# A change to a kernel

A Trainium2 kernel in raw Bass. Each change is traced through the code before it is run; then its result is given, and at the end why.

## The inputs

From the reference program:

~~~python
kernel_name = 'mk_gps_d2_gnn_r16_dc8b11'
~~~

The reference program's inputs, by name, type and shape:

~~~text
x: float32 [6250, 256]
src: int32 [106250]
dst: int32 [106250]
edge_attr_4: float32 [106250, 4]
edge_attr_8: float32 [106250, 8]
node_vec1: float32 [6250, 1]
L0_gnn_W: float32 [256, 256]
L0_gnn_att_src: float32 [4, 64]
L0_gnn_att_dst: float32 [4, 64]
L0_gnn_bias: float32 [256]
L0_mix_w_qkv: float32 [256, 768]
L0_mix_b_qkv: float32 [768]
L0_mix_kln_g: float32 [32]
L0_mix_kln_b: float32 [32]
L0_mix_vln_g: float32 [32]
L0_mix_vln_b: float32 [32]
L0_mix_w1: float32 [256, 256]
L0_mix_b1: float32 [256]
L0_mix_w2: float32 [256, 256]
L0_mix_b2: float32 [256]
L0_ffn_Wr: float32 [256, 8]
L0_ffn_br: float32 [8]
L0_ffn_W1: float32 [8, 256, 512]
L0_ffn_b1: float32 [8, 512]
L0_ffn_W2: float32 [8, 512, 256]
L0_ffn_b2: float32 [8, 256]
L0_ffn_gamma: float32 [256]
L0_ffn_beta: float32 [256]
L1_gnn_sc_w0: float32 [64, 64]
L1_gnn_sc_w1: float32 [64, 64]
L1_gnn_lin1_w0: float32 [64, 64]
L1_gnn_lin1_w1: float32 [64, 64]
L1_gnn_fc_w1: float32 [8, 64]
L1_gnn_fc_w2: float32 [64, 256]
L1_gnn_lin2_w00: float32 [64, 64]
L1_gnn_lin2_w01: float32 [64, 64]
L1_gnn_lin2_w10: float32 [64, 64]
L1_gnn_lin2_w11: float32 [64, 64]
L1_mix_Wqkv: float32 [1536, 256]
L1_mix_Wout: float32 [256, 512]
L1_mix_bout: float32 [256]
L1_ffn_attention_mask: float32 [8, 1, 1, 256]
L1_ffn_wr: float32 [256, 1]
L1_ffn_br: float32 [1]
L1_ffn_w1: float32 [256, 1024]
L1_ffn_b1: float32 [1024]
L1_ffn_w2: float32 [1024, 256]
L1_ffn_b2: float32 [256]
~~~

## The kernel

This version passes the check below. Parts that the changes do not touch are left out, as marked.

~~~python
from contextlib import ExitStack, contextmanager
import concourse.bass as bass
from concourse import mybir
F32 = mybir.dt.float32
I32 = mybir.dt.int32
BF16 = mybir.dt.bfloat16
U32 = mybir.dt.uint32
U16 = mybir.dt.uint16
ALU = mybir.AluOpType
ACT = mybir.ActivationFunctionType
AX = mybir.AxisListType
N = 6250
# ... lines 13 to 19 left out
GT = 5
GE = P * GT
FULL = E // GE
GROUPS = FULL + 1
TAIL = (E - FULL * GE) // GT
ETILES = GROUPS * GT
SLOTS = 6
AHEAD = 3
W = 64
NPAD = N + W
NB = 2
# ... lines 31 to 33 left out
SUB, W1, ST = 3, 32, 2
T1 = SUB * ST
GE1 = P * T1
FULL1 = E // GE1
GROUPS1 = FULL1 + 1
REPEATED = GROUPS1 * GE1 - E
QB1 = -(-GROUPS1 // NB)
SLOTS1 = QB1 * NB
PER = 5
LAST = PER * CHUNKS
# ... lines 44 to 72 left out
def blocks(eng, body):
    for u in range(SLOTS):
        body(u, u, u, u, None)
    with eng.Fori(1, CHUNKS + 1) as k:
        for r in range(SLOTS):
            body(k * SLOTS + r, r, SLOTS, SLOTS * CHUNKS + SLOTS - 1, k)
    for u in range(SLOTS * (CHUNKS + 1), GROUPS):
        body(u, u % SLOTS, u, u, None)
def turns(eng, body):
    m = 2 * PER
    for g in range(m):
        body(g, g, g, g, g // PER)
    with eng.Fori(1, LAST // m) as k:
        for r in range(m):
            body(k * m + r, r, m, LAST // m * m - 1, k * 2 + r // PER)
    for g in range(LAST // m * m, GROUPS1):
        body(g, g % m, g, g, g // PER)
def hold(eng, sem, value):
    eng.wait_ge(sem, value)
    eng.nop(nofuse=True)
def clear(pool, sems):
    numbers = sorted(s.num for s in sems)
# ... lines 95 to 107 left out
def ln_apply(nc, v, xn, x, mv, rn, tiles=2):
# ... lines 109 to 111 left out
    for t in range(tiles):
        last = nc.vector.tensor_scalar(xn[:, t, :], x[:, t, :], rn[:, t, 0:1], rn[:, t, 1:2], ALU.mult, ALU.add)
    return last
def front0(env, acc, den, iota, adst_all):
# ... lines 116 to 120 left out
    with ExitStack() as ctx:
        sb = lambda n, s, d=F32: ctx.enter_context(nc.sbuf_tensor("f0_" + n, s, d))
        pb = lambda n, s: ctx.enter_context(nc.psum_tensor("f0_" + n, s, F32))
# ... lines 124 to 139 left out
        grow, sp_ = sb("grow", [1, GROUPS]), sb("sp", [1, GROUPS])
        gdiag, dstT = sb("gdiag", [QB, 2, NB, QB]), sb("dstT", [P, ETILES])
        parts, rest = sb("parts", [R, 10, 3, H0], BF16), sb("rest", [R, 2, 10, H0])
        zpad = sb("zpad", [W, 3 * H0], BF16)
# ... lines 144 to 152 left out
        with nc.Block() as block:
# ... lines 154 to 205 left out
            def _(pool):
                nc.gpsimd.memset(mhalf[:, :], -0.5)
                nc.gpsimd.memset(zpad[:, :], 0.0).then_inc(s_zp, 1)
                nc.gpsimd.iota(iotaI[:, :], pattern=[[1, W]], base=0, channel_multiplier=0)
# ... lines 210 to 231 left out
            def _(v):
# ... lines 233 to 244 left out
                def floats():
                    nc.vector.memset(dstT[:, FULL * GT:ETILES], -1.0)
                    v.wait_ge(s_c, 1)
                    nc.vector.tensor_copy(iota, iotaI[:, :])
# ... lines 249 to 260 left out
                def relative():
# ... lines 262 to 264 left out
                    nc.vector.tensor_copy(grow[:, :], pR[0:1, 0:GROUPS])
                    nc.vector.tensor_copy(baseI[:, 0:GROUPS], pR[0:1, 0:GROUPS])
                    v.drain()
                    nc.vector.tensor_tensor(out=sp_[:, :], in0=pR[0:1, GROUPS:2 * GROUPS], in1=grow[:, :], op=ALU.subtract)
                    v.drain()
                    nc.vector.tensor_reduce(spanI[:, :], sp_[:, :], AX.X, ALU.max)
                    nc.vector.tensor_tensor(out=dstRel[:, 0:ETILES].rearrange("p (g j) -> p g j", j=GT),
                                            in0=dstT[:, :].rearrange("p (g j) -> p g j", j=GT),
                                            in1=pR[:, 0:GROUPS].unsqueeze(2).broadcast_to([P, GROUPS, GT]), op=ALU.subtract)
# ... lines 274 to 353 left out
            def _(pe):
# ... lines 355 to 366 left out
                        if lo >= 1:
                            pe.wait_ge(s_hrow, 2 * u + t - 1)
                        for k in range(2):
                            last = nc.tensor.matmul(pH[0:R, t, 0:C + 8], xnT[:, s % 4, k, t * R:t * R + R], wga[:, k, :],
                                                    start=k == 0, stop=k == 1)
                        last.then_inc(s_h, 1)
                def ranges():
                    pe.wait_ge(s_mm, 1)
                    for i in range(2):
                        to = pR[:, GROUPS * i:GROUPS * i + GROUPS]
                        nc.tensor.matmul(to[:, 0:FULL], ones[0:QB, :], gdiag[:, i, :, :].rearrange("q b n -> q (b n)"),
                                         start=True, stop=True)
                        last = nc.tensor.matmul(to[:, FULL:GROUPS], ones[0:1, :], gmt[:, i:i + 1], start=True, stop=True)
                    last.then_inc(s_row, 1)
                def step(u, s, lo, hi):
                    if lo == 7:
                        ranges()
                    transposes(u, s % 2, lo)
                    if lo == 1:
                        pe.wait_ge(s_wga, 1)
                    if lo >= 1:
                        products(u - 1, (s - 1) % 4, lo - 1)
                    if lo == CHUNKS - 1:
                        products(u, s, lo)
                chunks_unrolled(pe, step)
def window_loop(env, iotaW, one_pass, dma_sems, sems, width, groups, tiles, bases):
    nc, baseI, spanI = env["nc"], env["baseI"], env["spanI"]
    span = nc.values_load(spanI[0:1, 0:1], min_val=0, max_val=N - 1)
    with nc.Fori(0, span + 1, width):
        one_pass()
        with nc.Block() as block:
            @block.vector
            def _(v):
                nc.vector.tensor_scalar(iotaW, iotaW, float(width), None, ALU.add)
                nc.vector.tensor_scalar(baseI[:, 0:bases], baseI[:, 0:bases], float(width), float(N), ALU.add, ALU.min)
                v.drain()
            @block.gpsimd
            def _(pool):
                m = len(dma_sems)
                nc.gpsimd.inc_swdge_sem(dma_sems, [-(-(groups - i) // m) * tiles * 16 for i in range(m)], mode="sub")
                clear(pool, sems)
def one_hots(nc, env, iota, out, g):
    return nc.vector.tensor_tensor(
        out=out, in0=iota.unsqueeze(1).broadcast_to([P, GT, W]),
        in1=env["dstRel"][:, bass.ds(g * GT, GT)].unsqueeze(2).broadcast_to([P, GT, W]), op=ALU.is_equal)
def component_columns(t, k, h):
    n = 2 * k + h
    return t[:, 0:64] if n == 0 else t[:, 63 + n:252 + n + 1:3]
def edges0(env, acc, den, pI, adst_all):
    nc, a, sem, ident, ones = (env[k] for k in ("nc", "a", "sem", "ident", "ones"))
    srcI, baseI, g0, g0b = env["srcI"], env["baseI"], env["g0"], env["g0b"]
    pself = env["pself"]
    HD = 32
    LATE = SLOTS * (CHUNKS + 1)
    KEYS = [LATE + i for i in (2, 3, 6, 7, 8, 9)]
    with ExitStack() as ctx:
        sb = lambda n, s, d=F32: ctx.enter_context(nc.sbuf_tensor("e0_" + n, s, d))
        pb = lambda n, s: ctx.enter_context(nc.psum_tensor("e0_" + n, s, F32))
        ix = sb("ix", [P, SLOTS, GT], I32)
        rows = sb("rows", [P, SLOTS, GT, TAB0])
        dw = sb("dw", [W, SLOTS, 3 * H0], BF16)
        oh = sb("oh", [P, SLOTS, GT, W])
        ohT = sb("ohT", [W, 2, GT, P], BF16)
        ee = sb("ee", [P, 6, GT, H0])
        lg = sb("lg", [P, GT, H0])
        p = sb("p", [P, 3, GT, D0])
        ohp = sb("ohp", [P, 3, GT, H0, W])
# ... lines 434 to 444 left out
        iota = pI[:, 0:W]
        eq = pI[:, W:W + GT * W].rearrange("p (j n) -> p j n", n=W)
        s_gat = env["s_rows"]
        s_dw = [sem(f"e0_dw{i}") for i in range(SLOTS)]
# ... lines 449 to 473 left out
        blank = sb("blank", [8 * T1, T1 // 2 * P])
# ... lines 475 to 479 left out
        def one_pass():
            with nc.Block() as block:
                @block.gpsimd
                def _(pool):
                    def step(g, s, lo, hi, k):
                        if lo < SLOTS:
                            at = srcI[:, g * GT:(g + 1) * GT]
                        else:
                            at = ix[:, s, :]
                            hold(pool, s_ix, g - SLOTS + 1)
                        for j in range(GT):
                            nc.gpsimd.indirect_dma_start(
                                out=rows[:, s, j, :], out_offset=None, in_=env["tab0"],
                                in_offset=bass.IndirectOffsetOnAxis(ap=at[:, j:j + 1], axis=0))\
                              .then_inc(s_gat[s], 16)
                    blocks(pool, step)
                @block.sync
                def _(sp):
# ... lines 498 to 525 left out
                    def edge_mlp():
                        sp.wait_ge(s_zd, 16)
                        for j in range(T1):
# ... lines 529 to 553 left out
                    def ahead(lo, hi):
                        if lo == SLOTS - 1:
# ... lines 556 to 565 left out
                        if lo == GROUPS - 1:
# ... lines 567 to 569 left out
                            sp.wait_ge(s_ew, 16 * (T1 + 8 + 7))
                    def step(g, s, lo, hi, k):
# ... lines 572 to 574 left out
                        if lo >= SLOTS:
                            sp.wait_ge(s_E, g - SLOTS + 1)
                        sp.dma_start(dw[:, s, :], env["dst_tab"][bass.ds(base, W), :]).then_inc(s_dw[s], 16)
# ... lines 578 to 583 left out
                def _(act):
                    def stage(g, s, lo):
                        if lo >= SLOTS:
                            hold(act, s_acc, g - SLOTS + 1)
                            nc.scalar.copy(ix[:, s, :], srcI[:, bass.ds(g * GT, GT)]).then_inc(s_ix, 1)
                    def turn(g, s, lo):
# ... lines 590 to 592 left out
                        nc.scalar.copy(ohT[:, s % 2, :, :],
                                       pT[0:W, 0:P * GT].rearrange("p (j e) -> p j e", e=P))\
# ... lines 595 to 604 left out
                    def step(g, s, lo, hi, k):
# ... lines 606 to 612 left out
                        if hi <= GROUPS - 3:
                            turn(g + 2, (s + 2) % SLOTS, lo + 2)
# ... lines 615 to 622 left out
                        if hi <= GROUPS - 4:
                            stage(g + 3, (s + 3) % SLOTS, lo + 3)
# ... lines 625 to 632 left out
                        if lo == SLOTS - 1:
# ... lines 634 to 637 left out
                def _(v):
# ... lines 639 to 682 left out
                    def hots(g, s, lo):
                        if lo >= SLOTS:
                            v.wait_ge(s_acc, g - SLOTS + 1)
                        one_hots(nc, env, iota, oh[:, s, :, :], g).then_inc(s_oh, 1)
                    def add(g, s):
                        base = v.value_load(baseI[0:1, bass.ds(g, 1)], min_val=0, max_val=N)
                        v.wait_ge(s_acc, g + 1)
                        for q in range(2):
                            w = acc[D0 * q:D0 * (q + 1), :, bass.ds(base, W)]
                            part = pU[D0 * q:D0 * (q + 1), s % 2, 0:4 * W].rearrange("p (k h n) -> p k h n", k=2, h=2)
                            nc.vector.tensor_tensor(out=w, in0=w, in1=part[:, :, q, :], op=ALU.add)
                        w = den[:, bass.ds(base, W)]
                        nc.vector.tensor_tensor(out=w, in0=w, in1=pU[0:H0, s % 2, 4 * W:5 * W], op=ALU.add).then_inc(s_add, 1)
                    def exponents(g, s, lo):
                        v.wait_ge(s_gat[s], (g // SLOTS + 1) * 16 * GT)
# ... lines 698 to 717 left out
                    def weighted(g, s, lo):
                        v.wait_ge(s_p, g + 1)
                        v.wait_ge(s_eq, g + 1)
                        nc.vector.tensor_tensor(
                            out=ohp[:, s % 3, :, :, :], in0=eq.unsqueeze(2).broadcast_to([P, GT, H0, W]),
                            in1=p[:, s % 3, :, 0:H0].unsqueeze(3).broadcast_to([P, GT, H0, W]), op=ALU.mult)\
# ... lines 724 to 773 left out
                    def step(g, s, lo, hi, k):
# ... lines 775 to 784 left out
                        if hi <= GROUPS - 3:
                            hots(g + 2, (s + 2) % SLOTS, lo + 2)
                        if lo >= 1:
                            if lo >= 2:
                                v.wait_ge(s_ohp, g - 1)
                            one_hots(nc, env, iota, eq, g - 1).then_inc(s_eq, 1)
# ... lines 791 to 793 left out
                        if lo >= 1:
                            weighted(g - 1, (s - 1) % SLOTS, lo - 1)
# ... lines 796 to 826 left out
                        if lo == GROUPS - 1:
                            v.wait_ge(s_ohp, g)
                            one_hots(nc, env, iota, eq, g).then_inc(s_eq, 1)
# ... lines 830 to 836 left out
                def _(pe):
                    def turn(g, s, lo):
# ... lines 839 to 841 left out
                        for j in range(GT):
                            last = nc.tensor.transpose(pT[0:W, P * j:P * (j + 1)], oh[:, s, j, :], ident[:, :])
                        last.then_inc(s_T, 1)
                    def logits(g, s, lo):
                        pe.wait_ge(s_ohT, g + 1)
                        pe.wait_ge(s_dw[s], (g // SLOTS + 1) * 16)
# ... lines 848 to 853 left out
                    def sums(g, s, lo):
# ... lines 855 to 857 left out
                        for j in range(GT):
                            for k in range(2):
                                nc.tensor.matmul(pU[:, s % 2, 2 * W * k:2 * W * (k + 1)], rows[:, s, j, 128 * k:128 * k + 128],
                                                 ohp[:, s % 3, j, 2 * k:2 * k + 2, :], start=j + k == 0, stop=j == GT - 1,
                                                 skip_group_check=True)
                        for j in range(GT):
                            last = nc.tensor.matmul(pU[0:D0, s % 2, 4 * W:5 * W], p[:, s % 3, j, :], oh[:, s, j, :],
# ... lines 865 to 935 left out
                    def step(g, s, lo, hi, k):
# ... lines 937 to 954 left out
                        if hi <= GROUPS - 3:
                            turn(g + 2, (s + 2) % SLOTS, lo + 2)
                        if lo >= 2:
                            sums(g - 2, (s - 2) % SLOTS, lo - 2)
                        if hi <= GROUPS - 2:
                            logits(g + 1, (s + 1) % SLOTS, lo + 1)
                        if lo == SLOTS - 1:
                            pe.wait_ge(s_wq, 1)
                            nc.tensor.matmul(pKV[0:R, :], ones[0:1, 0:R], wkv[0:1, 2, :], start=True, stop=True)\
                              .then_inc(s_bp, 1)
                        if k is not None and s == 0:
                            gram(k, 1, 0)
                            pe.wait_ge(s_xk, 16 * k)
                            pe.wait_ge(s_pb, 2 * k - 1)
                            products(0)
                        if k is not None and s == 3:
                            gram(k, 0, 1)
                            pe.wait_ge(s_pb, 2 * k)
                            products(1)
                        if lo == LATE:
                            gram(CHUNKS + 1, 1, 0)
                        if LATE <= lo <= LATE + 5:
                            fold(lo - LATE)
                        if lo == hi and lo in KEYS:
                            key_weights(KEYS.index(lo))
                        if lo == GROUPS - 1:
                            sums(g - 1, (s - 1) % SLOTS, lo - 1)
                            sums(g, s, lo)
                    blocks(pe, step)
        window_loop(env, iota, one_pass, s_gat,
                    s_dw + [s_ix, s_oh, s_eq, s_T, s_ohT, s_E, s_lg, s_ed, s_p, s_ohp, s_acc, s_add,
                            s_xk, s_kv, s_sq, s_ss, s_sd, s_kvn, s_ks, s_qw, s_wq, s_bp, s_kvb, s_pb,
                            s_am, s_amT, s_am1, s_amr, s_amrc, s_amb, s_gb,
                            s_blank, s_zd, s_ew, s_kw, s_wo, s_t1, s_tc1, s_ld, s_fw] + s_td1 + list(s_f.values()),
                    W, GROUPS, GT, GROUPS)
def row_bc(ap, parts):
    return ap.rearrange("(o n) -> o n", o=1).broadcast_to([parts, ap.shape[0]])
def first_inputs(env):
    a, b = env["wk1"], env["wkv0"]
    return [tuple(t[0:n, i:i + 2 * w].rearrange("p (t c) -> p t c", t=2) for t, n, i, w in (
        (a, R, C * 2 * s, C), ((a, b)[s], R, 4 * C * (1 - s), TAB0), ((a, b)[s], 128, (4 * C) * (1 - s) + 2 * TAB0, CH)))
        for s in range(2)]
def back0(env, acc, den):
    nc, a, sem, ident, ones, stats = (env[k] for k in ("nc", "a", "sem", "ident", "ones", "stats"))
    cv = env["chunk_view"]
    g0, g0b, pself = env["g0"], env["g0b"], env["pself"]
    x_v, tab_v, x1_v = cv(env["x_in"]), cv(env["tab0"]), cv(env["x_d"][0])
    with ExitStack() as ctx:
        sb = lambda n, s, d=F32: ctx.enter_context(nc.sbuf_tensor("b0_" + n, s, d))
        pb = lambda n, s: ctx.enter_context(nc.psum_tensor("b0_" + n, s, F32))
        w2, crow = env["b0_w2"], env["b0_crow"]
        inputs_of = first_inputs(env) + [(sb(f"xt{i}", [R, 2, C]), sb(f"ht{i}", [R, 2, TAB0]), sb(f"xnT{i}", [128, 2, CH]))
                                         for i in (2, 3)]
        xt, ht, xnT = zip(*inputs_of)
        us = sb("us", [128, 2, 2, CH])
        ds_ = sb("ds", [H0, 2, CH])
        warm = sb("warm", [1, 1])
        gT = sb("gT", [128, 2, 2, CH])
        dn = sb("dn", [R, 2, H0])
# ... lines 1014 to 1286 left out
def ffn0(env, z):
# ... lines 1288 to 1291 left out
    with ExitStack() as ctx:
        sb = lambda n, s, d=F32: ctx.enter_context(nc.sbuf_tensor("m_" + n, s, d))
        pb = lambda n, s: ctx.enter_context(nc.psum_tensor("m_" + n, s, F32))
# ... lines 1295 to 1317 left out
        gm = sb("gm", [QB1, 2, NB, SUB])
# ... lines 1319 to 1323 left out
        dstT, dstI, gB = part(P, SLOTS1 * T1), part(P, SLOTS1 * T1).bitcast(I32), part(P, SLOTS1 * SUB)
        grow, sp_ = part(1, 2 * SLOTS1 * SUB).rearrange("o (i g) -> o i g", i=2), part(1, SLOTS1 * SUB)
# ... lines 1326 to 1346 left out
        with nc.Block() as block:
            @block.sync
            def _(sp):
# ... lines 1350 to 1360 left out
                def ranges():
                    sp.wait_ge(s_mm, 1)
                    for i in range(2):
                        sp.dma_start(gd[i, :].rearrange("(b q s) -> q b s", q=QB1, s=SUB), gm[:, i, :, :]).then_inc(s_gd, 16)
                def ranges_back():
                    sp.wait_ge(s_gd, 32)
                    sp.dma_start(grow[:, :, :], gd.rearrange("(o i) g -> o i g", o=1)).then_inc(s_row, 16)
                    sp.dma_start(gB[:, :], gd[0:1, :].broadcast_to([P, SLOTS1 * SUB])).then_inc(s_row, 16)
# ... lines 1369 to 1403 left out
                def step(u, s, lo, hi):
# ... lines 1405 to 1407 left out
                    if lo == 0:
# ... lines 1409 to 1413 left out
                        sp.dma_start(srcI[:, 0:SLOTS1 * T1], a["src_tiles1"]).then_inc(s_src, 16)
# ... lines 1415 to 1477 left out
            def _(pool):
# ... lines 1479 to 1482 left out
                nc.gpsimd.tensor_copy(env["iotaW"][:, :], env["iotaI"][:, :])
# ... lines 1484 to 1496 left out
            def _(v):
# ... lines 1498 to 1536 left out
                for i, op in enumerate((ALU.min, ALU.max)):
                    for b in range(NB):
                        nc.vector.tensor_reduce(gm[:, i, b, :], stf[:, b, :].rearrange("q (s e) -> q s e", s=SUB), AX.X, op)
                v.drain().then_inc(s_mm, 1)
                def relative():
# ... lines 1542 to 1544 left out
                    nc.vector.tensor_tensor(out=dstRel[:, 0:SLOTS1 * T1].rearrange("p (g j) -> p g j", j=ST),
                                            in0=dstT[:, :].rearrange("p (g j) -> p g j", j=ST),
                                            in1=gB[:, :].unsqueeze(2).broadcast_to([P, SLOTS1 * SUB, ST]), op=ALU.subtract)
# ... lines 1548 to 1550 left out
                    nc.vector.memset(dstRel[:, FULL1 * T1:FULL1 * T1 + whole * ST], -1.0)
                    nc.vector.memset(dstRel[0:part, FULL1 * T1 + whole * ST:FULL1 * T1 + whole * ST + ST], -1.0)
# ... lines 1553 to 1698 left out
def edges1(env, z):
    nc, a, sem, ident = (env[k] for k in ("nc", "a", "sem", "ident"))
    srcI, baseI = env["srcI"], env["baseI"]
    PAIRS = T1 // 2
    QW = SUB * W1
    HID = 512
    with ExitStack() as ctx:
        sb = lambda n, s, d=F32: ctx.enter_context(nc.sbuf_tensor("e1_" + n, s, d))
        pb = lambda n, s: ctx.enter_context(nc.psum_tensor("e1_" + n, s, F32))
        ix = sb("ix", [P, PER, T1], I32)
        rows = sb("rows", [P, PER, T1, C])
        es = sb("es", [P, PER, T1, 8])
        ea = sb("ea", [P, PER, T1, 4])
        esT = sb("esT", [8 * T1, 2, P])
        w1, w2 = env["e1_w1"], env["e1_w2"]
        hT = sb("hT", [128, 2, PAIRS, P])
        oh = sb("oh", [P, 2, T1, 4, W1])
        msg = sb("msg", [P, 2, T1, 8, 64])
        us = sb("us", [QW, 512])
        wkv = sb("wkv", [128, 2, 2 * HID])
        xk = env["m_gam"][:, :, 0:CH]
        kc, vc = (env[n][:, :].rearrange("p (i c) -> p i c", i=2) for n in ("keys", "values"))
        small = env["pself"][:, :, :].rearrange("p t h -> p (t h)")
        ssk, ssv, ab, sd, ri = (small[:, TILES + 16 * i:TILES + 16 * i + 16].rearrange("p (t h) -> p t h", t=2) for i in range(5))
        ta = small[:, TILES + 80:TILES + 88]
        pH = pb("pH", [128, 512])
        pT = pH[0:8 * T1, P * PAIRS:P * (PAIRS + 1)]
        pW, pU, pKV, pS = pb("pW", [P, 4, 512]), pb("pU", [128, 512]), pb("pKV", [128, 512]), pb("pS", [128, 512])
        iota = pW[:, 3, C:C + W1]
        eq = pW[:, 3, C + W1:C + W1 + T1 * W1].rearrange("p (j n) -> p j n", n=W1)
        woT = wkv[:, 0, :].rearrange("p (g c) -> p g c", g=4)
        wq = wkv[:, 1, :].rearrange("p (g c) -> p g c", g=4)
        dT = vc[:, 0, :].rearrange("p (g d) -> p g d", g=4)
        m1 = kc[:, :, :].rearrange("p i c -> p (i c)").rearrange("p (g c) -> p g c", g=4)
        s_gat = env["s_rows"][0:PER]
        s_es = [sem(f"e1_es{i}") for i in range(PER)]
        s_ix, s_T, s_esT, s_F, s_h, s_W, s_msg, s_eq, s_oh, s_acc, s_us, s_flip, s_add = (
            sem("e1_" + n) for n in ("ix", "T", "esT", "F", "silu", "W", "msg", "equal", "oh", "acc", "copied", "flip",
                                     "added"))
        s_wk, s_xk, s_kv, s_read, s_ab, s_sd, s_ri, s_vs, s_gram, s_cp = (
            sem("k1_" + n) for n in ("weights", "x", "products", "read", "squares", "deviations", "scales", "scaled",
                                     "gram", "kept"))
        s_wf, s_dT, s_M, s_m1, s_G, s_wl = (sem("g1_" + n) for n in ("weights", "masked", "M", "m1", "G", "later"))
        es_v, ea_v = (a[n][0:FULL1 * GE1].rearrange("(g s p j) f -> g p s (j f)", s=SUB, j=ST, p=P)
                      for n in ("edge_attr_8", "edge_attr_4"))
        es_t, ea_t = (a[n][E - GE1:E].rearrange("(s p j) f -> p s (j f)", j=ST, p=P) for n in ("edge_attr_8", "edge_attr_4"))
        def region(i):
            n = 2 * (i % 2)
            return pW[:, n:n + 2, C * (i // 2):C * (i // 2) + C]
        def in_chunks(hi):
            return hi < LAST
        def behind_chunk(lo):
            return PER <= lo < LAST + PER
        def one_pass():
            with nc.Block() as block:
# ... lines 1754 to 1765 stand in the diff
                              .then_inc(s_gat[r % PER], 16)
                    turns(pool, step)
                @block.sync
                def _(sp):
                    def chunk(c):
                        sp.dma_start(xk[:, :, :], env["xnT_d"][2][:, :, bass.ds(c * CH, CH)]).then_inc(s_xk, 16)
                    def step(g, r, lo, hi, c):
                        s = r % PER
                        if lo >= PER:
                            sp.wait_ge(s_T, g - PER + 1)
                            sp.wait_ge(s_oh, g - PER + 1)
                        e8, e4 = (es_t, ea_t) if lo == GROUPS1 - 1 else (es_v[g], ea_v[g])
                        sp.dma_start(es[:, s, :, :].rearrange("p (s j) f -> p s (j f)", j=ST), e8).then_inc(s_es[s], 16)
                        sp.dma_start(ea[:, s, :, :].rearrange("p (s j) f -> p s (j f)", j=ST), e4).then_inc(s_es[s], 16)
                        if lo == 1:
                            chunk(0)
                            sp.dma_start(wkv[:, :, :], env["wkv1_d"]).then_inc(s_wk, 16)
                        if in_chunks(hi) and lo >= PER and s == 3:
                            sp.wait_ge(s_kv, 4 * c)
                            chunk(c)
                        if lo == LAST + 1:
                            sp.wait_ge(s_kv, 4 * CHUNKS)
                            sp.dma_start(woT, env["woT1_d"]).then_inc(s_wf, 16)
                            sp.dma_start(wq, a["L1_mix_Wqkv"].rearrange("(i p) k -> p i k", p=128)[:, 0:4, :])\
                              .then_inc(s_wf, 16)
                            sp.dma_start(env["b1_wr"], a["L1_ffn_wr"].rearrange("k o -> o k").broadcast_to([R, C]))\
                              .then_inc(s_wl, 16)
                        if lo == GROUPS1 - 1:
# ... lines 1794 to 1800 left out
                def _(act):
                    def stage(g, s, lo):
                        if lo >= PER:
                            hold(act, s_msg, PAIRS * (g - PER + 1))
                            nc.scalar.copy(ix[:, s, :], srcI[:, bass.ds(g * T1, T1)]).then_inc(s_ix, 1)
# ... lines 1806 to 1822 left out
                    def squares(c, n, lo):
                        t, b = n // 2, n % 2
                        if lo >= PER:
# ... lines 1826 to 1843 left out
                    def step(g, r, lo, hi, c):
                        q = r % PER
# ... lines 1846 to 1849 left out
                        if hi <= GROUPS1 - 4:
                            stage(g + 3, (q + 3) % PER, lo + 3)
                        if hi <= GROUPS1 - 2:
# ... lines 1853 to 1857 left out
                        if hi <= GROUPS1 - 2:
# ... lines 1859 to 1874 left out
                        if lo == GROUPS1 - 1:
# ... lines 1876 to 1879 left out
                def _(v):
                    def base_of(g, i):
                        return v.value_load(baseI[0:1, bass.ds(g * SUB + i, 1)], min_val=0, max_val=N)
                    def add(g, lo, i, base):
                        if i == 0:
                            v.wait_ge(s_flip, g + 1)
                        if lo >= 1 or i >= 1:
                            v.wait_ge(s_add, SUB * g + i)
                        w = z[:, :, bass.ds(base, W1)]
                        part = pU[:, 0:4 * QW].rearrange("p (k n) -> p k n", k=4)[:, :, W1 * i:W1 * (i + 1)]
# ... lines 1890 to 1894 left out
                        nc.vector.scalar_tensor_tensor(out=ab[:, t, :], in0=ssv[:, t, :], scalar=64.0 * EPS, in1=ta[:, :],
                                                       op0=ALU.add, op1=ALU.mult).then_inc(s_ab, 1)
                    def inverse(c, t):
                        v.wait_ge(s_sd, 2 * c + t + 1)
                        nc.vector.reciprocal(ri[:, t, :], sd[:, t, :]).then_inc(s_ri, 1)
                    def step(g, r, lo, hi, c):
                        q, s = r % PER, r % 2
                        if lo == 0:
                            nc.vector.tensor_copy(iota, env["iotaW"][:, 0:W1])
                            v.drain()
                        if lo >= 1:
                            v.wait_ge(s_oh, g)
                        nc.vector.tensor_tensor(
                            out=eq, in0=iota.unsqueeze(1).broadcast_to([P, T1, W1]),
                            in1=env["dstRel"][:, bass.ds(g * T1, T1)].unsqueeze(2).broadcast_to([P, T1, W1]),
                            op=ALU.is_equal).then_inc(s_eq, 1)
                        if lo >= 2:
                            v.wait_ge(s_acc, g - 1)
                        v.wait_ge(s_es[q], (c + 1) * 32)
                        v.wait_ge(s_eq, g + 1)
                        nc.vector.tensor_tensor(
                            out=oh[:, s, :, :, :], in0=eq.unsqueeze(2).broadcast_to([P, T1, 4, W1]),
                            in1=ea[:, q, :, :].unsqueeze(3).broadcast_to([P, T1, 4, W1]), op=ALU.mult).then_inc(s_oh, 1)
                        bases = []
                        v.wait_ge(s_gat[q], (c + 1) * 16 * T1)
                        for i in range(PAIRS):
                            if lo >= 1:
                                bases.append(base_of(g - 1, i))
                            js = slice(2 * i, 2 * i + 2)
                            v.wait_ge(s_W, g * PAIRS + i + 1)
                            wa = region(i).rearrange("p j (b q c) -> p j b q c", b=2, q=2)
                            m = msg[:, s, js, :, :]
                            x0 = rows[:, q, js, 0:64].unsqueeze(2).broadcast_to([P, 2, 2, 64])
                            nc.vector.tensor_tensor(out=m[:, :, 0:8:7, :], in0=wa[:, :, :, 0, :], in1=x0, op=ALU.mult)
                            for j in range(2):
                                last = nc.vector.tensor_tensor(
                                    out=m[:, j, 1:7, :].rearrange("p (b q) c -> p b q c", b=2), in0=wa[:, j, :, 1:2, :].broadcast_to([P, 2, 3, 64]),
                                    in1=rows[:, q, 2 * i + j, 64:256].rearrange("p (q c) -> p q c", q=3).unsqueeze(1)
                                    .broadcast_to([P, 2, 3, 64]), op=ALU.mult)
                            last.then_inc(s_msg, 1)
                        if lo >= 1:
                            for i in range(SUB):
                                add(g - 1, lo - 1, i, bases[i])
                        if in_chunks(hi) and q in (2, 4):
                            variances(c, q // 2 - 1)
                        if in_chunks(hi) and q == 3:
                            inverse(c, 0)
                        if behind_chunk(lo) and q == 0:
                            inverse(c - 1, 1)
                        if lo == LAST + 4:
# ... lines 1945 to 1950 left out
                        if lo == GROUPS1 - 1:
                            bases = [base_of(g, i) for i in range(SUB)]
                            for i in range(SUB):
                                add(g, lo, i, bases[i])
# ... lines 1955 to 1957 left out
                def _(pe):
# ... lines 1959 to 1983 left out
                    def sums(g, r, lo, j):
                        if j == 0:
                            pe.wait_ge(s_msg, (g + 1) * PAIRS)
                            pe.wait_ge(s_oh, g + 1)
                            if lo >= 1:
                                hold(pe, s_add, SUB * g)
                        for c in range(4):
                            for i in range(SUB):
                                m = msg[:, r % 2, ST * i + j, :, :]
                                u8 = pU[W1 * i:W1 * i + W1, :].rearrange("p (b c) -> p b c", b=8)
# ... lines 1994 to 2043 left out
                    def step(g, r, lo, hi, c):
                        q = r % PER
# ... lines 2046 to 2052 left out
                        if hi <= GROUPS1 - 2:
                            front(g + 1, (q + 1) % PER, lo + 1, c + (1 if q == PER - 1 else 0))
                        if lo >= 1:
                            sums(g - 1, r + 1, lo - 1, 0)
                        second(g, r, lo, 1)
                        if lo >= 1:
                            sums(g - 1, r + 1, lo - 1, 1)
                        if hi <= GROUPS1 - 2:
                            first(g + 1, r + 1)
                        second(g, r, lo, 2)
                        if lo >= 1:
                            flip(g - 1)
                        if in_chunks(hi) and q < 4:
                            products(c, q, lo)
                        if behind_chunk(lo) and q in (0, 2):
                            gram(c - 1, q // 2)
                        for n in range(2):
                            if lo == LAST + 6 + 2 * n:
                                fold(n)
                        if lo == LAST + 10:
                            folded()
                        if lo == GROUPS1 - 1:
                            for j in range(ST):
                                sums(g, r, lo, j)
                            flip(g)
                            pe.drain()
                    turns(pe, step)
        window_loop(env, env["iotaW"][:, :], one_pass, s_gat,
                    s_es + [s_ix, s_T, s_esT, s_F, s_h, s_W, s_msg, s_eq, s_oh, s_acc, s_us, s_flip, s_add,
                            s_wk, s_xk, s_kv, s_read, s_ab, s_sd, s_ri, s_vs, s_gram, s_cp, s_wf, s_dT, s_M, s_m1, s_G, s_wl],
                    W1, GROUPS1, T1, SLOTS1 * SUB)
def second_inputs(env):
    return [(env[n][0:R, 0:2 * C].rearrange("p (t c) -> p t c", t=2),
             env[n][:, 2 * C:2 * C + 2 * CH].rearrange("p (k n) -> p k n", k=2)) for n in ("keys", "values")]
def back1(env, z):
    nc, a, sem, ident, stats, attr = (env[k] for k in ("nc", "a", "sem", "ident", "stats", "attr"))
    cv = env["chunk_view"]
    x2_v, xn_v, out_v = cv(env["x_d"][1]), cv(env["xn3"]), cv(env["out"])
    wsel = env["wsel"]
    with ExitStack() as ctx:
        sb = lambda n, s, d=F32: ctx.enter_context(nc.sbuf_tensor("b1_" + n, s, d))
        pb = lambda n, s: ctx.enter_context(nc.psum_tensor("b1_" + n, s, F32))
        sc_w, lin2, wr, br = (env["b1_" + n] for n in ("sc", "lin2", "wr", "br"))
        xt, xnT = zip(*second_inputs(env), (sb("xt", [R, 2, C]), sb("xnT", [128, 2, CH])))
        zs = sb("zs", [128, 2, 4, CH])
        ga = sb("ga", [R, 2, 2, C])
        ya = sb("ya", [R, 2, C])
        x3 = sb("x3", [R, 2, 2, C])
        yy = sb("yy", [R, 2, 2, C])
        xn = sb("xn", [R, 2, 2, C])
        pr = sb("pr", [R, 2, C])
        bn, mv, ve, mhalf = sb("bn", [R, 2, 6]), sb("mv", [R, 2, 2]), sb("ve", [R, 2]), sb("mhalf", [R, 2])
        rn = sb("rn", [R, 2, 3, 2])
        pA, pB = pb("pA", [R, 2, 512]), pb("pB", [R, 2, 512])
        s_ld = [sem(f"b1_load{i}") for i in range(3)]
# ... lines 2108 to 2253 left out
def ffn1(env):
# ... lines 2255 to 2258 left out
    CT = KEPT // R
    UNITS = -(-CT // 2)
# ... lines 2261 to 2263 left out
    tiles = lambda u: 1 if u == UNITS - 1 else 2
    with ExitStack() as ctx:
        sb = lambda n, s, d=F32: ctx.enter_context(nc.sbuf_tensor("o_" + n, s, d))
        pb = lambda n, s: ctx.enter_context(nc.psum_tensor("o_" + n, s, F32))
# ... lines 2268 to 2271 left out
        onesB, before, beforeB = sb("onesB", [R, R], BF16), sb("before", [R, 2, R]), sb("beforeB", [R, 2, R], BF16)
# ... lines 2273 to 2298 left out
        late, cp, ct, kept = (sb(n, [R, CT]) for n in ("late", "c_p", "c_t", "kept"))
# ... lines 2300 to 2310 left out
        s_w, s_iota, s_tri, s_cast, s_cnt, s_tot, s_col, s_colb, s_pre, s_ob, s_rp, s_A, s_B, s_ix = (
            sem("o_" + n) for n in ("weights", "iota", "triangles", "casts", "counts", "totals", "columns", "columns_spread",
                                    "prefixes", "tiles", "rows", "onehots", "gathered", "ix"))
        s_xg, s_yg, s_sc = env["s_rows"][0:2], env["s_rows"][2:4], env["s_rows"][4:6]
        s_T, s_xT, s_H, s_g, s_O, s_y, s_o, s_cw = (
            sem("o_" + n) for n in ("T", "xT", "H", "gelu", "O", "y", "out", "routed"))
        def select(v):
# ... lines 2318 to 2415 left out
            ts(late[:, :], pS[0:R, 0:CT], 64.0, None, ALU.is_ge)
            nc.vector.tensor_copy(cp[:, :], pS[0:R, CT:2 * CT])
            v.drain()
            stt(out=ct[:, :], in0=late[:, :], scalar=-64.0, in1=pS[0:R, 0:CT], op0=ALU.mult, op1=ALU.add)
# ... lines 2420 to 2422 left out
            ts(kept[:, :], late[:, :], -1.0, 1.0, ALU.mult, ALU.add)
            v.drain()
        with nc.Block() as block:
# ... lines 2426 to 2433 left out
            def _(pool):
                nc.gpsimd.iota(rungI[:, :], pattern=[[1, LADDER]], base=1, channel_multiplier=0).then_inc(s_iota, 1)
                for i in range(3):
                    nc.gpsimd.memset(stepc[:, i, :], float(16 ** (3 - i)))
                nc.gpsimd.iota(stepI[:, :], pattern=[[1, CT]], base=0, channel_multiplier=0)
                nc.gpsimd.iota(colI[:, :], pattern=[[1, R]], base=-int(OUT), channel_multiplier=0)
                nc.gpsimd.iota(tI[:, :], pattern=[[1, CHUNKS], [0, 2]], base=0, channel_multiplier=0)
                nc.gpsimd.iota(pI[:, :], pattern=[[1, 2]], base=0, channel_multiplier=2)
# ... lines 2442 to 2460 left out
                def rows(u):
                    for t in range(tiles(u)):
                        nc.gpsimd.indirect_dma_start(out=xg[:, u % 4, t, :], out_offset=None, in_=env["xn3"],
                                                     in_offset=offset(u, t)).then_inc(s_xg[u % 2], 16)
                def residuals(u):
                    for t in range(tiles(u)):
                        nc.gpsimd.indirect_dma_start(out=yg[:, u % 4, t, :], out_offset=None, in_=env["out"],
                                                     in_offset=offset(u, t)).then_inc(s_yg[u % 2], 16)
                def scatter(u):
                    pool.wait_ge(s_o, u + 1)
                    for t in range(tiles(u)):
# ... lines 2472 to 2486 left out
                for i in range(2):
                    pool.wait_ge(s_sc[i], 16 * sum(tiles(u) for u in range(i, UNITS, 2)))
            @block.scalar
            def _(act):
# ... lines 2491 to 2500 left out
                def inputs(u):
# ... lines 2502 to 2504 left out
                    n = R * tiles(u)
# ... lines 2506 to 2508 left out
                for u in range(UNITS):
                    n = R * tiles(u)
# ... lines 2511 to 2522 left out
            def _(pe):
# ... lines 2524 to 2551 left out
                def turn(u):
                    if u >= 1:
                        pe.wait_ge(s_xT, u)
                    pe.wait_ge(s_xg[u % 2], 16 * sum(tiles(i) for i in range(u % 2, u + 1, 2)))
                    for k in range(2):
                        for t in range(tiles(u)):
# ... lines 2558 to 2560 left out
                def hidden(u):
                    pe.wait_ge(s_xT, u + 1)
                    n = R * tiles(u)
# ... lines 2564 to 2575 left out
                for u in range(UNITS):
# ... lines 2577 to 2580 left out
                    for t in range(tiles(u)):
# ... lines 2582 to 2590 left out
            def _(v):
                select(v)
                v.wait_ge(s_w, 64)
                for u in range(UNITS):
                    s, n = u % 2, tiles(u)
                    v.wait_ge(s_xg[s], 16 * sum(tiles(i) for i in range(s, u + 1, 2)))
# ... lines 2597 to 2607 left out
                    if u >= 2:
                        v.wait_ge(s_sc[s], 16 * sum(tiles(i) for i in range(s, u, 2)))
                    v.wait_ge(s_yg[s], 16 * sum(tiles(i) for i in range(s, u + 1, 2)))
# ... lines 2611 to 2614 left out
        with nc.Block() as block:
            @block.gpsimd
            def _(pool):
                taken = [16 * sum(tiles(u) for u in range(i, UNITS, 2)) for i in range(2)]
                nc.gpsimd.inc_swdge_sem(env["s_rows"], taken * 3, mode="sub")
@contextmanager
def phase(env):
    nc, used = env["nc"], []
    with ExitStack() as ctx:
        def sem(name):
            used.append(ctx.enter_context(nc.semaphore(name)))
# ... lines 2626 to 2632 left out
def gps_kernel(nc, a, out):
# ... lines 2634 to 2637 left out
    with nc.allow_non_contiguous_dma(reason="bias columns and rows of a strided weight"), ExitStack() as ctx:
        sb = lambda n, s, d=F32: ctx.enter_context(nc.sbuf_tensor(n, s, d))
        env = dict(
            nc=nc, a=a, chunk_view=chunk_view, x_in=a["x"], out=out,
            tab0=dram("tab0", (N, TAB0)),
            dst_tab=dram("dst_tab", (NPAD, 3 * H0), BF16),
            tab1=dram("tab1", (N, C)),
            xnT_d=[dram(f"xnT{i}", (128, 2, N)) for i in range(3)],
            x_d=[dram(f"xres{i}", (N, C)) for i in range(2)],
            xn3=dram("xn3", (N, C)),
            gf1_d=dram("part_range", (2, SLOTS1 * SUB)),
            ew1_d=dram("edge_w1", (8 * T1, T1 // 2, P)),
            ew2_d=dram("edge_w2", (128, C)), wkv1_d=dram("kv1_all", (128, 2, 1024)), woT1_d=dram("out1_all", (128, 4, C)),
            ident=sb("ident", [128, 128]), ones=sb("ones", [128, 128]), zeros=sb("zeros", [1, 128]),
            stats=sb("stats", [R, TILES, 2]), mask1=sb("mask1", [128, 128]),
            m_wr=sb("router_w", [128, 2, E8]), m_br=sb("router_b", [1, E8]), m_gam=sb("ffn0_norm", [128, 2, C]),
            spanI=sb("span", [1, 1], I32),
            g0=sb("mix0_g", [128, 2, C]), g0b=sb("mix0_b", [128, 2]),
            pself=sb("pself", [R, TILES, H0]),
            x1sum=sb("x1sum", [128, 2]), b1_br=sb("router1_b", [R, 1]), wsel=sb("wsel", [R, TILES]),
            srcI=sb("src", [P, max(ETILES, SLOTS1 * T1)], I32),
            dstRel=sb("dst_rel", [P, max(ETILES, SLOTS1 * T1)]),
            baseI=sb("base", [1, SLOTS1 * SUB], I32),
            iotaI=sb("iota_i", [P, W], I32), iotaW=sb("iota", [P, W]))
        env["s_rows"] = [ctx.enter_context(nc.semaphore(f"edge_rows{i}")) for i in range(SLOTS)]
        ident, ones, zeros = env["ident"], env["ones"], env["zeros"]
        with phase(env):
            s_zero = env["sem"]("const_zeroed")
            with nc.Block() as block:
                @block.gpsimd
                def _(pool):
                    nc.gpsimd.memset(ident[:, :], 0.0).then_inc(s_zero, 1)
                    nc.gpsimd.memset(ones[:, :], 1.0)
                    nc.gpsimd.memset(zeros[:, :], 0.0)
                    pool.wait_ge(s_zero, 1)
                    nc.gpsimd.affine_select(out=ident[:, :], in_=ident[:, :], compare_op=ALU.not_equal, fill=1.0,
                                            base=0, pattern=[[-1, 128]], channel_multiplier=1)
                    pool.drain()
        with ExitStack() as first:
            acc = first.enter_context(nc.sbuf_tensor("sum0", [128, 2, NPAD], F32))
            den = first.enter_context(nc.sbuf_tensor("den0", [H0, NPAD], F32))
            env["b0_w2"] = first.enter_context(nc.sbuf_tensor("b0_w2", [128, 2, C], F32))
            env["b0_crow"] = first.enter_context(nc.sbuf_tensor("b0_crow", [3, 4, C], F32))
            env["mask0"] = first.enter_context(nc.sbuf_tensor("head_mask", [128, 128], F32))
            env["wk1"], env["wkv0"] = (first.enter_context(nc.sbuf_tensor(n, [128, w], F32))
                                       for n, w in (("key_weights", 8 * C), ("kv_weights", 6 * C)))
            with phase(env), nc.psum_tensor("window0", [P, 512], F32) as pI, \
                    nc.sbuf_tensor("dst_logits", [R, TILES, 8], F32) as adst_all:
                front0(env, acc, den, pI[:, 0:W], adst_all)
# ... lines 2687 to 2689 left out
        with ExitStack() as second:
            z = second.enter_context(nc.sbuf_tensor("sum1", [128, 4, NPAD], F32))
            for name, shape in (("b1_sc", [128, 2, 128]), ("b1_lin2", [128, 2, 64]),
                                ("e1_w1", [8 * T1, T1 // 2, 128]), ("e1_w2", [128, C]),
                                ("keys", [128, 1024]), ("values", [128, 1024])):
                env[name] = second.enter_context(nc.sbuf_tensor(name, shape, F32))
# ... lines 2696 to 2707 left out
def tiles1(index):
    import numpy as np
    last = index[E - GE1:E]
    slots = np.concatenate([index[0:FULL1 * GE1]] + [last] * (SLOTS1 - FULL1)).reshape(SLOTS1, SUB, P, ST)
    return slots.transpose(2, 0, 1, 3).reshape(P, SLOTS1 * T1)
# ... lines 2713 to 2732 left out
~~~

## The check

Each version is built for the chip and then run in the instruction-level simulator with its race detector on. The run must end, and the outputs must be finite and agree with the reference within bounds. A version can fail by a data race, a semaphore race, a deadlock, NaN or inf, wrong values, a read of memory that it has not written, or a refusal by the build. The simulator fills memory that was never written with NaN and refuses most reads of bytes that still belong to an earlier tile. The race detector takes semaphore waits and drains, with what follows from them, as order. Queue order serves between TensorE's matmuls and transposes, except in the row-tile case below; on another engine it does not order a compute instruction's write after an earlier compute instruction's read, whatever the distance. It also counts as data races, when nothing orders them, two engines on one PSUM bank and 32-partition quadrant, reads included; two matmuls from different row tiles of one tiling mode into one bank and quadrant; and two Pool instructions in which different Q7 cores both read or both write the same 16 partitions, the cores being counted from each operand's start partition. A wait on an engine's compute instruction covers its earlier compute instructions. Most reads of SBUF or PSUM bytes last written under another tensor's name are refused, padding included.

## Change 1, to the kernel above

~~~diff
--- before.py
+++ after.py
@@ -1754,12 +1754,16 @@
                 @block.gpsimd
                 def _(pool):
                     def step(g, r, lo, hi, c):
+                        if lo >= 1:
+                            hold(pool, s_gat[(r - 1) % PER], (c + (r % PER > 0)) * 16 * T1 - 16)
                         if lo < PER:
                             at = srcI[:, g * T1:(g + 1) * T1]
                         else:
                             at = ix[:, r % PER, :]
                             hold(pool, s_ix, g - PER + 1)
                         for j in range(T1):
+                            if j == T1 // 2:
+                                hold(pool, s_gat[r % PER], c * 16 * T1 + 16 * (T1 // 2 - 1))
                             nc.gpsimd.indirect_dma_start(
                                 out=rows[:, r % PER, j, :], out_offset=None, in_=env["tab1"],
                                 in_offset=bass.IndirectOffsetOnAxis(ap=at[:, j:j + 1], axis=0))\
~~~

### Trace

1. Hunk in the Pool `step` of `edges1`. First addition: for `lo >= 1`, a `hold` on `s_gat[(r - 1) % PER]` at `(c + (r % PER > 0)) * 16 * T1 - 16`. Second addition: at `j == T1 // 2`, a `hold` on `s_gat[r % PER]` at `c * 16 * T1 + 16 * (T1 // 2 - 1)`. No buffer, shape or index changes. Constants: `SUB, W1, ST = 3, 32, 2`, so T1 = 6, and PER = 5.

2. Which group does the first hold refer to? At g=1, r=1, c=0 it waits on slot 0 for 1*96-16 = 80. At g=5, r=5, c=1, `r % PER` is 0, so it waits on slot 4 for 96-16 = 80. In the loop at k=1, r=0, c=2, slot 4 waits for 192-16 = 176, and group 9 is the second use of slot 4, total 192. At r=7, k=1, g=17, c=3: slot 1 waits for 4*96-16 = 368, and group 16 is its fourth use, total 384. The tail passes `g % m` and `g // PER`, so the same arithmetic holds up to GROUPS1-1. Each target names the preceding group minus one gather.

3. Can either hold block for ever? Before the first hold all six gathers of g-1 are issued, so its semaphore reaches 96 per use and passes the target. At j=3 of group 0, three gathers have been issued, total 48, and the target is 0+16*2 = 32. At g=17, slot 2, c=3, the target is 288+32 = 320 against 336 issued. Pool waits only for DMAs already sent, and those do not need a later Pool instruction. There is no cycle with `s_ix` either, because ACT and Vector wait for groups already issued.

4. Are the new values legal for the builder? `c` is an int or an expression in k; the code already passes `(c + 1) * 16 * T1` and `2 * k - 1` to waits. `c + True` adds one and `c + False` zero. `hold` adds a wait and a `nop` on Pool, neither with an operand in memory.

5. What increments can meet the mid-group wait? The line `.then_inc(s_gat[r % PER], 16)` belongs to each of the gathers j=0, 1, 2, all in flight at once. The wait needs 32 of 48. The Trainium skill's DMA page says a semaphore counts up to 16 SDMA engines that finish independently, that completion is not FIFO per issuing engine, and that two in-flight DMAs sharing a semaphore can fill each other's counts. Gathers 0 and 1, 0 and 2, 1 and 2, or portions of all three can therefore supply 32. Nothing between the three issues orders their completions.

6. Are earlier uses of the slot at least settled? For lo >= 5, `hold(pool, s_ix, g - PER + 1)` follows ACT's `hold(act, s_msg, PAIRS * (g - PER + 1))`, and `s_msg` follows Vector's `v.wait_ge(s_gat[q], (c + 1) * 16 * T1)`. The base of c*96 is thus complete and ordered; the ambiguity lies wholly within the current six.

7. The first hold has the same shape. At g=1, six gathers sharing slot 0 can be in flight, worth 96, and the wait asks for 80. The mid-group hold of group 0 saw some 32, which does not fix which increment is still missing. Any one of the remaining gathers may be the late one.

8. Does a data access depend on the partial counts? Vector still waits for the full `(c + 1) * 16 * T1` before reading `rows[:, q, ...]`, and a full total is met only by all six. The rows being rewritten stay guarded by `s_ix`. The data remain right; only the partial wait is ambiguous.

9. Does the pass end stay sound? `inc_swdge_sem(dma_sems, ..., mode="sub")` subtracts the full tile totals, which are unchanged, after the block in which Vector has waited for them. The new waits precede it on Pool itself, so a second pass starts from zero.

10. Weighing: no deadlock, no new memory access, and values intact. The fault is a wait on a partial sum of independent DMA completions, first at group 0, j=3 (32 of 48), then at group 1 (80 of 96). The check counts a wait that different increments can meet as a semaphore race, and this holds on every schedule in which the detector treats the gathers as unordered. The remaining doubt is whether it takes gathers of one Pool queue as completing in order. The forecast is a semaphore race.

Verdict before the run: it fails with a semaphore race (chance of passing: 23 in 100).

### Result

The version failed with a semaphore race.

~~~text
SemaphoreRace: Pool (I-8931) waits for semaphore $100 edge_rows0 >= 32, which can be met by Pool (I-8923) (incremented it to 16), Pool (I-8926) (incremented it to 32) and also by Pool (I-8926) (incremented it to 32), Pool (I-8929) (incremented it to 48): on hardware the wait may pass after either.
~~~

## Trying a fix

Step 5 found it: Pool's wait `edge_rows0 >= 32` can be met by I-8923 and I-8926, or by I-8926 and I-8929, since three gathers are outstanding. Step 7 finds the same in the first hold, 80 of 96. Both targets must count every gather issued so far.

~~~diff
--- before.py
+++ after.py
@@ -1756,5 +1756,5 @@
                     def step(g, r, lo, hi, c):
                         if lo >= 1:
-                            hold(pool, s_gat[(r - 1) % PER], (c + (r % PER > 0)) * 16 * T1 - 16)
+                            hold(pool, s_gat[(r - 1) % PER], (c + (r % PER > 0)) * 16 * T1)
                         if lo < PER:
                             at = srcI[:, g * T1:(g + 1) * T1]
@@ -1764,5 +1764,5 @@
                         for j in range(T1):
                             if j == T1 // 2:
-                                hold(pool, s_gat[r % PER], c * 16 * T1 + 16 * (T1 // 2 - 1))
+                                hold(pool, s_gat[r % PER], c * 16 * T1 + 16 * (T1 // 2))
                             nc.gpsimd.indirect_dma_start(
                                 out=rows[:, r % PER, j, :], out_offset=None, in_=env["tab1"],
~~~

At group 0 the middle wait now needs 48 of 48, and group 1 starts after 96 of 96; later uses of a slot add whole multiples of 96. No subset suffices, and later increments are issued behind the wait. All awaited gathers are already issued, so neither hold can deadlock. Pacing stays, though stricter by one gather. Totals and the final subtraction are unchanged. A small risk remains in how register-valued waits inside the loop are handled. Chance of passing: 93 in 100.

The patched version passed the check.

The pass bears out full totals at both holds together; neither edit was run alone, and the patched version was not run on a chip. It adds more order than needed: the change left 16 counts outstanding across each hold, which may be spread over several gathers (so "stricter by one gather" is right only as a count), and now no gather issued before a hold is in flight on the awaited semaphore behind it. "Both targets must count every gather issued so far" is too strong: a gather left in flight could count on a semaphore of its own. No other printed place needs mending.

## Why change 1 failed

The deciding rule, from the Trainium skill's DMA page, is that a partial count on a semaphore shared by DMAs in flight names none of them; only the full total does. Before the change Pool had no wait on these semaphores in `edges1`, and Vector's `(c + 1) * 16 * T1` took the full total.

On a chip the failing wait could pass on a different pair, but no data access relies on it: Vector reads `rows` after the full total, and a slot is refilled only behind `s_ix`. By the code, only the checker objects (not run on a chip).

The trace in hindsight. The forecast was right, and by the right cause; step 5 decided it. Recounted: 80 at g = 1, 176 at g = 10 and 368 of 384 at g = 17 for the first hold, and 320 against 336 for the mid-group hold at g = 17, all as written. The result settles the doubt left in step 10: the detector does not take gathers of one Pool queue as completing in order. The first hold of step 7 was not reported, so its race was not shown by a run; the patched version lacks it, since its target there is a full total. Step 3's freedom from deadlock for the targets of the change rests on the code; the pass shows it for the larger targets of the patched version.

To carry over. When a wait is added on a semaphore that several DMAs in flight share, check that every increment which the target leaves out is ordered after the wait, or after the increments that the wait counts. While the left-out DMA is in flight together with the counted ones, the partial total does not say which has finished.
